# Expert feed-forward tile count cut to its bound, with a shorter index look-ahead, and token layer-norm output divided between two engines

A Trainium2 kernel in raw Bass, reviewed for correctness before it was run.

## The reference

~~~python
import numpy as np
import jax
import jax.numpy as jnp
def _softmax(x, axis=-1):
    return jax.nn.softmax(x, axis=axis)
def _gelu(x):
    return jax.nn.gelu(x, approximate=True)
def _silu(x):
    return jax.nn.silu(x)
def _sigmoid(x):
    return jax.nn.sigmoid(x)
def _layernorm(x, axis=-1, eps=1e-05):
    m = jnp.mean(x, axis=axis, keepdims=True)
    v = jnp.var(x, axis=axis, keepdims=True)
    return (x - m) / jnp.sqrt(v + eps)
def _scatter_add(tgt, idx, src, axis=0):
    return tgt.at[idx].add(src)
def _segment_sum(src, seg, n):
    return jax.ops.segment_sum(src, seg, n)
kernel_name = 'mk_metaformer_d1_conv_nhwc512_r4_652646'
def setup_inputs(seed: int=0):
    np.random.seed(seed)
    _w = jnp.asarray
    def _rec_inputs():
        import jax
        import jax.numpy as jnp
        _gk = jax.random.key(seed)
        x = -0.000125 + 0.9999 * jax.random.normal(jax.random.fold_in(_gk, 1), (1, 32, 128, 128), jnp.float32)
        return x
    x = _rec_inputs()
    def _L0_conv_setup():
        import jax, jax.numpy as jnp
        import numpy as np
        DZ = 32
        DC = 32
        B, L = (1, 128)
        def _ln(x, w, b, eps=1e-05):
            mu = jnp.mean(x, axis=-1, keepdims=True)
            var = jnp.mean(jnp.square(x - mu), axis=-1, keepdims=True)
            return (x - mu) * jax.lax.rsqrt(var + eps) * w + b
        def _lin(x, w, b):
            return x @ w + b
        key = jax.random.key(seed)
        ks = jax.random.split(key, 32)
        s_z = 1.0 / np.sqrt(DZ)
        s_c = 1.0 / np.sqrt(DC)
        d = {'z1': jax.random.normal(ks[0], (B, DZ, L, L), jnp.float32), 'z2': jax.random.normal(ks[1], (B, DZ, L, L), jnp.float32), 'z3': jax.random.normal(ks[2], (B, DZ, L, L), jnp.float32), 'ln1_w': jnp.ones((DZ,), jnp.float32), 'ln1_b': jnp.zeros((DZ,), jnp.float32), 'ln2_w': jnp.ones((DZ,), jnp.float32), 'ln2_b': jnp.zeros((DZ,), jnp.float32), 'ln3_w': jnp.ones((DZ,), jnp.float32), 'ln3_b': jnp.zeros((DZ,), jnp.float32), 'ln5_w': jnp.ones((DC,), jnp.float32), 'ln5_b': jnp.zeros((DC,), jnp.float32)}
        names = ['l1', 'l2', 'l3', 'l4', 'g1', 'g2', 'g3', 'g4']
        for i, n in enumerate(names):
            d[n + '_w'] = jax.random.normal(ks[3 + i], (DZ, DC), jnp.float32) * s_z
            d[n + '_b'] = jnp.zeros((DC,), jnp.float32)
        d['l5_w'] = jax.random.normal(ks[11], (DC, DZ), jnp.float32) * s_c
        d['l5_b'] = jnp.zeros((DZ,), jnp.float32)
        d['g5_w'] = jax.random.normal(ks[12], (DC, DZ), jnp.float32) * s_c
        d['g5_b'] = jnp.zeros((DZ,), jnp.float32)
        return d
    _L0_conv_all = _L0_conv_setup()
    _L0_conv_in = {k: v for k, v in _L0_conv_all.items() if k in ('z2', 'z3', 'ln1_w', 'ln1_b', 'ln2_w', 'ln2_b', 'ln3_w', 'ln3_b', 'ln5_w', 'ln5_b', 'l1_w', 'l1_b', 'l2_w', 'l2_b', 'l3_w', 'l3_b', 'l4_w', 'l4_b', 'l5_w', 'l5_b', 'g1_w', 'g1_b', 'g2_w', 'g2_b', 'g3_w', 'g3_b', 'g4_w', 'g4_b', 'g5_w', 'g5_b')}
    del _L0_conv_all
    def _L0_ffn_setup():
        import jax, jax.numpy as jnp
        import numpy as np
        B, S, H, E, K = (8, 512, 128, 8, 2)
        key = jax.random.key(seed)
        ks = jax.random.split(key, 6)
        scale = 1.0 / np.sqrt(H)
        return {'x': jax.random.normal(ks[0], (B, S, H), dtype=jnp.float32), 'W_g': jax.random.normal(ks[1], (H, E), dtype=jnp.float32) * scale, 'w1': jax.random.normal(ks[2], (E, H, 4 * H), dtype=jnp.float32) * scale, 'b1': jnp.zeros((E, 4 * H), dtype=jnp.float32), 'w2': jax.random.normal(ks[3], (E, 4 * H, H), dtype=jnp.float32) * (1.0 / np.sqrt(4 * H)), 'b2': jnp.zeros((E, H), dtype=jnp.float32)}
    _L0_ffn_all = _L0_ffn_setup()
    _L0_ffn_in = {k: v for k, v in _L0_ffn_all.items() if k in ('W_g', 'w1', 'b1', 'w2', 'b2')}
    del _L0_ffn_all
    return {'x': x, 'L0_conv_z2': _L0_conv_in['z2'], 'L0_conv_z3': _L0_conv_in['z3'], 'L0_conv_ln1_w': _L0_conv_in['ln1_w'], 'L0_conv_ln1_b': _L0_conv_in['ln1_b'], 'L0_conv_ln2_w': _L0_conv_in['ln2_w'], 'L0_conv_ln2_b': _L0_conv_in['ln2_b'], 'L0_conv_ln3_w': _L0_conv_in['ln3_w'], 'L0_conv_ln3_b': _L0_conv_in['ln3_b'], 'L0_conv_ln5_w': _L0_conv_in['ln5_w'], 'L0_conv_ln5_b': _L0_conv_in['ln5_b'], 'L0_conv_l1_w': _L0_conv_in['l1_w'], 'L0_conv_l1_b': _L0_conv_in['l1_b'], 'L0_conv_l2_w': _L0_conv_in['l2_w'], 'L0_conv_l2_b': _L0_conv_in['l2_b'], 'L0_conv_l3_w': _L0_conv_in['l3_w'], 'L0_conv_l3_b': _L0_conv_in['l3_b'], 'L0_conv_l4_w': _L0_conv_in['l4_w'], 'L0_conv_l4_b': _L0_conv_in['l4_b'], 'L0_conv_l5_w': _L0_conv_in['l5_w'], 'L0_conv_l5_b': _L0_conv_in['l5_b'], 'L0_conv_g1_w': _L0_conv_in['g1_w'], 'L0_conv_g1_b': _L0_conv_in['g1_b'], 'L0_conv_g2_w': _L0_conv_in['g2_w'], 'L0_conv_g2_b': _L0_conv_in['g2_b'], 'L0_conv_g3_w': _L0_conv_in['g3_w'], 'L0_conv_g3_b': _L0_conv_in['g3_b'], 'L0_conv_g4_w': _L0_conv_in['g4_w'], 'L0_conv_g4_b': _L0_conv_in['g4_b'], 'L0_conv_g5_w': _L0_conv_in['g5_w'], 'L0_conv_g5_b': _L0_conv_in['g5_b'], 'L0_ffn_W_g': _L0_ffn_in['W_g'], 'L0_ffn_w1': _L0_ffn_in['w1'], 'L0_ffn_b1': _L0_ffn_in['b1'], 'L0_ffn_w2': _L0_ffn_in['w2'], 'L0_ffn_b2': _L0_ffn_in['b2']}
def reference(x, L0_conv_z2, L0_conv_z3, L0_conv_ln1_w, L0_conv_ln1_b, L0_conv_ln2_w, L0_conv_ln2_b, L0_conv_ln3_w, L0_conv_ln3_b, L0_conv_ln5_w, L0_conv_ln5_b, L0_conv_l1_w, L0_conv_l1_b, L0_conv_l2_w, L0_conv_l2_b, L0_conv_l3_w, L0_conv_l3_b, L0_conv_l4_w, L0_conv_l4_b, L0_conv_l5_w, L0_conv_l5_b, L0_conv_g1_w, L0_conv_g1_b, L0_conv_g2_w, L0_conv_g2_b, L0_conv_g3_w, L0_conv_g3_b, L0_conv_g4_w, L0_conv_g4_b, L0_conv_g5_w, L0_conv_g5_b, L0_ffn_W_g, L0_ffn_w1, L0_ffn_b1, L0_ffn_w2, L0_ffn_b2):
    import jax
    import jax.numpy as jnp
    def _L0_conv_ref(z1, z2, z3, ln1_w, ln1_b, ln2_w, ln2_b, ln3_w, ln3_b, ln5_w, ln5_b, l1_w, l1_b, l2_w, l2_b, l3_w, l3_b, l4_w, l4_b, l5_w, l5_b, g1_w, g1_b, g2_w, g2_b, g3_w, g3_b, g4_w, g4_b, g5_w, g5_b):
        import jax, jax.numpy as jnp
        import numpy as np
        DZ = 32
        DC = 32
        B, L = (1, 128)
        def _ln(x, w, b, eps=1e-05):
            mu = jnp.mean(x, axis=-1, keepdims=True)
            var = jnp.mean(jnp.square(x - mu), axis=-1, keepdims=True)
            return (x - mu) * jax.lax.rsqrt(var + eps) * w + b
        def _lin(x, w, b):
            return x @ w + b
        a = _ln(jnp.transpose(z1, (0, 2, 3, 1)), ln1_w, ln1_b)
        b_ = _ln(jnp.transpose(z2, (0, 2, 3, 1)), ln2_w, ln2_b)
        c = _ln(jnp.transpose(z3, (0, 2, 3, 1)), ln3_w, ln3_b)
        r = a
        z12 = _lin(a, l1_w, l1_b) * jax.nn.sigmoid(_lin(a, g1_w, g1_b))
        z13 = _lin(a, l2_w, l2_b) * jax.nn.sigmoid(_lin(a, g2_w, g2_b))
        p2 = _lin(b_, l3_w, l3_b) * jax.nn.sigmoid(_lin(b_, g3_w, g3_b))
        p3 = _lin(c, l4_w, l4_b) * jax.nn.sigmoid(_lin(c, g4_w, g4_b))
        t1 = jnp.einsum('bikc,bkjc->bijc', p2, z12)
        t2 = jnp.einsum('bikc,bjkc->bjic', p3, z13)
        z = t1 + t2
        z = jax.nn.sigmoid(_lin(r, g5_w, g5_b)) * _lin(_ln(z, ln5_w, ln5_b), l5_w, l5_b)
        z = jax.nn.elu(z)
        return jnp.transpose(z, (0, 3, 1, 2))
    def _L0_ffn_ref(x, W_g, w1, b1, w2, b2):
        import jax, jax.numpy as jnp
        import numpy as np
        B, S, H, E, K = (8, 512, 128, 8, 2)
        logits = jnp.einsum('bsh,he->bse', jax.lax.stop_gradient(x), W_g)
        probs = jax.nn.softmax(logits, axis=-1)
        top_w, top_idx = jax.lax.top_k(probs, K)
        h = jnp.einsum('bsh,ehf->bsef', x, w1) + b1
        h = jax.nn.gelu(h, approximate=False)
        expert_out = jnp.einsum('bsef,efh->bseh', h, w2) + b2
        sel = jnp.take_along_axis(expert_out, top_idx[..., None], axis=2)
        out = jnp.einsum('bskh,bsk->bsh', sel, top_w)
        return out
    def _gn(v, G=32, eps=1e-05):
        B_, H_, W_, C_ = v.shape
        g = v.reshape(B_, H_, W_, G, C_ // G)
        m = jnp.mean(g, axis=(1, 2, 4), keepdims=True)
        s = jnp.var(g, axis=(1, 2, 4), keepdims=True)
        return ((g - m) / jnp.sqrt(s + eps)).reshape(v.shape)
    def _ln_c(v, eps=1e-06):
        m = jnp.mean(v, axis=-1, keepdims=True)
        s = jnp.var(v, axis=-1, keepdims=True)
        return (v - m) / jnp.sqrt(s + eps)
    def _ln_t(v, eps=1e-05):
        m = jnp.mean(v, axis=-1, keepdims=True)
        s = jnp.var(v, axis=-1, keepdims=True)
        return (v - m) / jnp.sqrt(s + eps)
    def _to_tokens(v):
        B_, H_, W_, C_ = v.shape
        return v.reshape(B_, H_ * W_, C_)
    def _from_tokens(t, like):
        return t.reshape(like.shape)
    x = x + _L0_conv_ref(_ln_c(x), L0_conv_z2, L0_conv_z3, L0_conv_ln1_w, L0_conv_ln1_b, L0_conv_ln2_w, L0_conv_ln2_b, L0_conv_ln3_w, L0_conv_ln3_b, L0_conv_ln5_w, L0_conv_ln5_b, L0_conv_l1_w, L0_conv_l1_b, L0_conv_l2_w, L0_conv_l2_b, L0_conv_l3_w, L0_conv_l3_b, L0_conv_l4_w, L0_conv_l4_b, L0_conv_l5_w, L0_conv_l5_b, L0_conv_g1_w, L0_conv_g1_b, L0_conv_g2_w, L0_conv_g2_b, L0_conv_g3_w, L0_conv_g3_b, L0_conv_g4_w, L0_conv_g4_b, L0_conv_g5_w, L0_conv_g5_b)
    t = _to_tokens(x)
    t = t + _L0_ffn_ref(_ln_t(t), L0_ffn_W_g, L0_ffn_w1, L0_ffn_b1, L0_ffn_w2, L0_ffn_b2)
    x = _from_tokens(t, x)
    return x
_drawn_inputs = setup_inputs
def setup_inputs(seed=0):
    import zlib
    import numpy as np
    out = dict(_drawn_inputs(seed))
    spreads = {'L0_conv_ln1_w': (1.0, 0.2),
     'L0_conv_ln1_b': (0.0, 0.1),
     'L0_conv_ln2_w': (1.0, 0.2),
     'L0_conv_ln2_b': (0.0, 0.1),
     'L0_conv_ln3_w': (1.0, 0.2),
     'L0_conv_ln3_b': (0.0, 0.1),
     'L0_conv_ln5_w': (1.0, 0.2),
     'L0_conv_ln5_b': (0.0, 0.1),
     'L0_conv_l1_b': (0.0, 0.1),
     'L0_conv_l2_b': (0.0, 0.1),
     'L0_conv_l3_b': (0.0, 0.1),
     'L0_conv_l4_b': (0.0, 0.1),
     'L0_conv_l5_b': (0.0, 0.1),
     'L0_conv_g1_b': (0.0, 0.387),
     'L0_conv_g2_b': (0.0, 0.441),
     'L0_conv_g3_b': (0.0, 0.406),
     'L0_conv_g4_b': (0.0, 0.519),
     'L0_conv_g5_b': (0.0, 0.385),
     'L0_ffn_b1': (0.0, 0.304),
     'L0_ffn_b2': (0.0, 0.1)}
    factors = {}
    for name, (base, spread) in spreads.items():
        noise = np.random.default_rng([zlib.crc32(name.encode()), seed]).standard_normal(out[name].shape)
        drawn = base * np.exp(spread * noise) if base else spread * noise
        out[name] = jnp.asarray(drawn.astype(out[name].dtype))
    for name, factor in factors.items():
        out[name] = (out[name] * factor).astype(out[name].dtype)
    return out
~~~

## The kernel before

This version passed the check below.

Parts that the change does not touch are left out, as marked.

~~~python
from contextlib import ExitStack
import concourse.bass as bass
from concourse import mybir
ALU = mybir.AluOpType
ACT = mybir.ActivationFunctionType
F32 = mybir.dt.float32
BF16 = mybir.dt.bfloat16
I32 = mybir.dt.int32
AX = mybir.AxisListType
P = 128
C = 32
Q = P // C
CH = P // Q
NCH = 4
SLOTS = 10
NA = 9
GROUPS = [(0, 5), (5, 7), (7, 9), (9, 10)]
E_ = 8
F = 512
K_ = F // P
TOP = 2
TILES = 72
ROWS_ = TILES + 4
AHEAD = 8
BODY = 8
RING = 8
EPS_C, EPS = 1e-6, 1e-5
def build(nc, x, z2, z3, conv_w, conv_b, ln_p, W_g, w1, b1, w2, b2, out):
    with ExitStack() as ctx:
        def sb(name, shape, dt=F32):
            return ctx.enter_context(nc.sbuf_tensor(name, shape, dt))
        def sem(name):
            return ctx.enter_context(nc.semaphore(name))
        bank = [ctx.enter_context(nc.psum_tensor(f"bank{i}", [P, 512], F32)) for i in range(8)]
        X = sb("X", [P, C, P])
        Z23 = sb("Z23", [P, 2, C, P])
        Z2, Z3 = Z23[:, 0], Z23[:, 1]
        ZA = sb("ZA", [P, C, P])
        ZB = sb("ZB", [P, C, P])
        ZD = sb("ZD", [P, P, C])
        p2T = sb("p2T", [P, C, P])
        p3T = sb("p3T", [P, C, P])
        z12, z13 = Z2, Z3
        R = sb("R", [P, SLOTS, Q, C])
        RS = sb("RS", [P, SLOTS, Q, C])
# ... lines 46 to 48 left out
        BD = sb("BD", [P, NA, Q, C])
# ... lines 50 to 55 left out
        BB = sb("BB", [96, P], BF16)
# ... lines 57 to 64 left out
        sg = sb("sg", [P, 2, 256])
        epsc = sb("epsc", [P, 1])
        onec = sb("onec", [P, 1])
        bn = sb("bn", [P, C, 6])
        st = sb("st", [P, 8, C])
        mu = sb("mu", [P, P])
        var = sb("var", [P, P])
        rsd = sb("rsd", [P, P])
        sig5 = ZA[:].rearrange("p a b -> p (a b)").rearrange("p (j c) -> p j c", c=C)
        Zt = ZB[:].rearrange("p a b -> p (a b)").rearrange("p (j c) -> p j c", c=C)
        T5 = p2T
        elu_b = p3T[:].rearrange("p a b -> p (a b)")[:, 0:2048].rearrange("p (k n f) -> p k n f", k=2, n=2)
        um, ue = elu_b[:, 0], elu_b[:, 1]
        PARTS = [(0, 8), (8, 16), (16, 24), (24, 28), (28, 32)]
        Z1_ACT = 24
        NZ = 16
        cen_bank = [0, 1, 4, 5, 6, 7]
        proj_bank = [6, 7, 4, 5]
        BIASES = [(5, 7, 6, 0), (7, 9, 6, 256), (9, 10, 7, 0), (4, 5, 7, 128), (0, 4, 5, 0)]
        NORM = [1, 2, 3, 0, 0]
        w1s = Z2.rearrange("p c j -> p (c j)")
        w2s = Z3.rearrange("p c j -> p (c j)")
        b1r = sb("b1r", [E_ * K_, P])
        b1T = sb("b1T", [P, E_ * K_])
        b2s = sb("b2s", [P, E_ * P])
        XL = ZB
        XT = p2T
        BH = p3T[:].rearrange("p a b -> p (a b)").bitcast(BF16).rearrange("p (r n) -> p r n", n=TOP * C)
        AW = sb("AW", [P, 2, TILES, TOP * C], BF16)
        count_r = ZDf.bitcast(BF16).rearrange("p (r n) -> p r n", n=TOP * C)
        wg = sb("wg", [P, E_])
# ... lines 96 to 104 left out
        M_ = sb("M_", [P, C * E_], BF16)
# ... lines 106 to 120 left out
        XTf = XT[:].rearrange("p c i -> p (c i)")
        xg = XTf[:, 0:1024].rearrange("p (n h) -> p n h", n=RING)
        xgT = sb("xgT", [P, 2, P])
        hs = XTf[:, 1024:2048].rearrange("p (n f) -> p n f", n=2)
        hg = XTf[:, 2048:3072].rearrange("p (n f) -> p n f", n=2)
        w1t = XTf[:, 3072:4096].rearrange("p (n f) -> p n f", n=2)
        in_tile = XTf.bitcast(BF16)[:, 0:TILES * TOP * C].rearrange("p (t n) -> p t n", t=TILES)
        ys = sb("ys", [P, RING, P])
        Y1, Y2 = p2T, p3T
        xrows = nc.dram_tensor("xrows", (C * P, P), F32)
        yrows = nc.dram_tensor("yrows", ((TOP * C + TILES) * P, P), F32)
        g_in = [sem(f"g_in{i}") for i in range(RING)]
        y_in = [sem(f"y_in{i}") for i in range(10)]
        sct = [sem(f"sct{i}") for i in range(RING)]
        s = {n: sem(n) for n in (
            "w_in xr_out tbn tst trs xln txl txlc lgt rt_ rex wk rank vmm aw_set ve idx_set te_set cst b1_in b1_turned b1_set count_set "
            "ftx fxc fw1 fm1 fad fge fm2 fy fsi fgi pool_go y_scaled y_sum fin").split()}
        s |= {n: sem(n) for n in (
            "wts_in ones_set r_zero diag_in lnp_in braw_in bd_in x_in z2a_in z2b_in z3_in "
            "consts lnb_set bd_set bias_mm bsum_set b_step bb_set rs_set mh_set "
            "cenz sqz varz lnz rnz zn z_one z_plus "
            "pr2 sg2 gate2 pr3 sg3 gate3 "
            "xbn xst xrs z1 z1a z1_bias amu acen asq avar ars anorm "
            "t1 t1c t1d pra sga gata g5mm g5s tz tzc tzd ein einc "
            "t5 t5c cen5 sq5 var5 ln5 rn5 norm5 pr5 u5 um5 ue5 y5 x2 out_done").split()}
        block = ctx.enter_context(nc.Block())
        x_v = x.rearrange("a c i j -> i (a c) j")
        out_v = out.rearrange("a c i j -> i (a c) j")
        def rsqrt(act, out, v, ready, count, done, before):
            act.preload_act_table_set("natural_log_exp_and_others")
            act.wait_ge(s[ready], count)
            act.activation(out, v, ACT.Ln).then_inc(s[done], 1)
            act.wait_ge(s[done], before + 1)
            act.activation(out, out, ACT.Exp, scale=-0.5).then_inc(s[done], 1)
        def z1(eng, a, b, signal):
            eng.wait_ge(s["xrs"], 2)
            for c in range(a, b):
                eng.tensor_scalar(ZA[:, c, :], X[:, c, :], st[:, 2, c:c + 1], st[:, 6, c:c + 1],
                                  ALU.subtract, ALU.mult).then_inc(s[signal], 1)
        def elu_exp(act, n):
            act.wait_ge(s["um5"], n + 1)
            if n >= 2:
                act.wait_ge(s["y5"], n - 1)
            act.activation(ue[:, n % 2, :], um[:, n % 2, :], ACT.Exp).then_inc(s["ue5"], 1)
        def elu_add(dve, n):
            U = sig5[:, 16 * n:16 * n + 16, :].rearrange("p j c -> p (j c)")
            dve.wait_ge(s["ue5"], n + 1)
            dve.scalar_tensor_tensor(U, ue[:, n % 2, :], -1.0, U, ALU.add, ALU.max).then_inc(s["y5"], 1)
        def x_add(pool, n):
            pool.wait_ge(s["y5"], n + 1)
            xs = X[:, :, 16 * n:16 * n + 16].rearrange("p c j -> p j c")
            pool.tensor_tensor(xs, xs, sig5[:, 16 * n:16 * n + 16, :], ALU.add).then_inc(s["x2"], 1)
        def row_stats(dve, eps, tag, base):
            me, mo, ve, vo = bn[:, :, 1], bn[:, :, 4], bn[:, :, 2], bn[:, :, 5]
            dve.tensor_tensor(st[:, 0, :], me, mo, ALU.add).then_inc(s[tag], 1)
            dve.tensor_tensor(st[:, 1, :], me, mo, ALU.subtract).then_inc(s[tag], 1)
            dve.tensor_tensor(st[:, 3, :], ve, vo, ALU.add).then_inc(s[tag], 1)
            dve.wait_ge(s[tag], base + 3)
            dve.tensor_scalar(st[:, 2, :], st[:, 0, :], 0.5, None, ALU.mult)
            dve.scalar_tensor_tensor(st[:, 4, :], st[:, 1, :], 0.25, st[:, 1, :], ALU.mult, ALU.mult)\
                .then_inc(s[tag], 1)
            dve.tensor_scalar(st[:, 7, :], st[:, 3, :], 1.0 / P, eps, ALU.mult, ALU.add).then_inc(s[tag], 1)
            dve.wait_ge(s[tag], base + 5)
            dve.tensor_tensor(st[:, 5, :], st[:, 7, :], st[:, 4, :], ALU.add).then_inc(s[tag], 1)
        def past(eng, signal, r, n):
            if not isinstance(r, int) or BODY * r + n > 0:
                eng.wait_ge(signal, BODY * r + n)
        expert_of = {}
        def load_experts(eng, r, quad):
            _, vals = nc.values_load_multi_w_load_instructions(
                tile_e[0:1, bass.ds(BODY * r + 4 * quad, 4)], engines=(eng.engine,), min_val=0, max_val=E_ - 1,
                skip_runtime_bounds_check_because="the table's entries are a count of 0 to 8, cut at 7")
            for n, v in enumerate(vals):
                expert_of[4 * quad + n] = v
        def tiles(eng, experts, *stages):
            def body(r, first):
                for n in range(first, BODY):
                    if experts and n == 0:
                        load_experts(eng, r, 0)
                    if experts and n >= 0 and n % 4 == 1:
                        load_experts(eng, r, n // 4 + 1)
                    for stage, ahead in stages:
                        if not isinstance(r, int) or 0 <= BODY * r + n + ahead < TILES:
                            stage(r, n + ahead)
            if experts:
                load_experts(eng, 0, 0)
            body(0, -AHEAD)
            with eng.Fori(1, TILES // BODY - 1) as r:
                body(r, 0)
            body(TILES // BODY - 1, 0)
        def busy_work(pe, n, slots=4):
            for _ in range(n):
                pe.matmul(bank[3][:, 0:slots * P], blk[:], RS[:, 0:slots].rearrange("p s q c -> p (s q c)"),
                          start=True, stop=True)
        def logits(pe, n):
            pe.wait_ge(s["txlc"], n + 1)
            for c in range(4 * n, 4 * n + 4):
                mm = pe.matmul(bank[6][:, c * E_:(c + 1) * E_], XT[:, c, :], wg[:], start=True, stop=True)
            mm.then_inc(s["lgt"], 1)
        @block.sync
        def _(sp):
            for h in range(0, C, C // 2):
                for q in range(Q):
                    sp.dma_start(Z2[q * C:(q + 1) * C, h:h + C // 2, :], z2[0, :, q * C + h:q * C + h + C // 2, :])\
                        .then_inc(s["z2b_in" if h else "z2a_in"], 16)
            sp.wait_ge(s["r_zero"], 2)
            for q in range(Q):
                sp.dma_start(R[q * C:(q + 1) * C, :, q, :], conv_w).then_inc(s["diag_in"], 16)
            for q in range(Q):
                sp.dma_start(lnp[q * C:(q + 1) * C, :, :], ln_p).then_inc(s["lnp_in"], 16)
            sp.dma_start(braw[:, :], conv_b[NA, :].partition_broadcast(96)).then_inc(s["braw_in"], 16)
            sp.dma_start(X[:, :, :], x_v).then_inc(s["x_in"], 16)
            for q in range(Q):
                sp.dma_start(Z3[q * C:(q + 1) * C, :, :], z3[0, :, q * C:(q + 1) * C, :]).then_inc(s["z3_in"], 16)
            for q in range(Q):
                sp.dma_start(BD[q * C:(q + 1) * C, :, q, :], conv_b[0:NA, :].partition_broadcast(C))\
                    .then_inc(s["bd_in"], 16)
            sp.dma_start(b1r[:], b1.rearrange("e (k f) -> (e k) f", k=K_)).then_inc(s["b1_in"], 16)
            sp.dma_start(wg[:], W_g).then_inc(s["w_in"], 16)
            sp.dma_start(b2s[:], b2.rearrange("e h -> (e h)").partition_broadcast(P)).then_inc(s["w_in"], 16)
            sp.wait_ge(s["ein"], 8)
            sp.dma_start(w1s.rearrange("p (e f) -> p e f", e=E_), w1.rearrange("e h f -> h e f")).then_inc(s["w_in"], 16)
            sp.dma_start(w2s.rearrange("p (e k h) -> p e k h", e=E_, h=P), w2.rearrange("e (k p) h -> p e k h", p=P))\
                .then_inc(s["w_in"], 16)
            xr = xrows.ap().rearrange("(c i) j -> i c j", i=P)
            for n in range(4):
                sp.wait_ge(s["xln"], 8 * n + 8)
                sp.dma_start(xr[:, 8 * n:8 * n + 8, :], XL[:, 8 * n:8 * n + 8, :]).then_inc(s["xr_out"], 16)
            for u in range(RING):
                sp.wait_ge(sct[u], 16 * (TILES // RING))
            yr = yrows.ap()[0:TOP * C * P, :].rearrange("(k c i) j -> k i c j", k=TOP, i=P)
            for n, (a, b) in enumerate(PARTS):
                for k, Y in reversed(list(enumerate((Y1, Y2)))):
                    sp.dma_start(Y[:, a:b, :], yr[k][:, a:b, :]).then_inc(y_in[2 * n + k], 16)
            for n, (a, b) in enumerate(PARTS):
                sp.wait_ge(s["fin"], n + 1)
                sp.dma_start(out_v[:, a:b, :], X[:, a:b, :]).then_inc(s["out_done"], 16)
            sp.wait_ge(s["out_done"], 16 * len(PARTS))
        @block.gpsimd
        def _(pool):
            pool.memset(ident[:], 0.0).then_inc(s["ones_set"], 1)
            pool.wait_ge(s["ones_set"], 1)
            pool.affine_select(out=ident[:], in_=ident[:], compare_op=ALU.not_equal, fill=1.0, base=0,
                               pattern=[[-1, P]], channel_multiplier=1).then_inc(s["ones_set"], 1)
            pool.memset(onec[:], 1.0).then_inc(s["z_one"], 1)
            pool.memset(lower[:], 1.0).then_inc(s["cst"], 1)
            pool.wait_ge(s["cst"], 1)
            pool.affine_select(out=lower[:], in_=lower[:], compare_op=ALU.is_gt, fill=0.0, base=0,
                               pattern=[[1, P]], channel_multiplier=-1).then_inc(s["cst"], 1)
            imp = dict(allow_small_or_imprecise_dtypes=True)
            pool.iota(iota_w[:], pattern=[[1, P]], base=0, channel_multiplier=0, **imp).then_inc(s["cst"], 1)
            pool.iota(iota_p[:], pattern=[[0, 1]], base=0, channel_multiplier=1, **imp).then_inc(s["cst"], 1)
            pool.iota(spare[:], pattern=[[P, TILES]], base=(TOP * C + 1) * P, channel_multiplier=1, **imp)\
                .then_inc(s["cst"], 1)
            pool.iota(cnum[:], pattern=[[1, TOP * C]], base=1, channel_multiplier=0, **imp).then_inc(s["cst"], 1)
            pool.iota(w8[:], pattern=[[-1, E_]], base=E_, channel_multiplier=0, **imp).then_inc(s["cst"], 1)
            pool.iota(thr[:], pattern=[[P, C]], base=0, channel_multiplier=0, **imp).then_inc(s["cst"], 1)
            bs = bsum
            pool.wait_ge(s["bsum_set"], 1)
            pool.tensor_copy(bhi[:], bs).then_inc(s["b_step"], 1)
            pool.wait_ge(s["b_step"], 1)
            pool.tensor_tensor(bs, bs, bhi[:], ALU.subtract).then_inc(s["b_step"], 1)
            pool.wait_ge(s["b_step"], 2)
            pool.tensor_copy(bmid[:], bs).then_inc(s["b_step"], 1)
            pool.wait_ge(s["b_step"], 3)
            pool.tensor_tensor(bs, bs, bmid[:], ALU.subtract).then_inc(s["b_step"], 1)
            pool.wait_ge(s["z_one"], 1)
            for g in range(NZ):
# ... lines 289 to 291 left out
            for k in range(NCH):
                d = slice(k * CH, (k + 1) * CH)
                pool.wait_ge(s["amu"], 2 * k + 2)
                pool.tensor_tensor(ZA[:, :, d], ZA[:, :, d], mu[:, d].unsqueeze(1).to_broadcast([P, C, CH]),
                                   ALU.subtract).then_inc(s["acen"], 1)
            pool.wait_ge(s["acen"], NCH)
            pool.wait_ge(s["ars"], 2)
            pool.wait_ge(s["bb_set"], 3)
            for k in range(NCH):
                d = slice(k * CH, (k + 1) * CH)
                pool.tensor_tensor(ZD[:, d, :], ZA[:, :, d].rearrange("p c j -> p j c"),
                                   rsd[:, d].unsqueeze(2).to_broadcast([P, CH, C]), ALU.mult).then_inc(s["anorm"], 1)
            for n in range(7):
                x_add(pool, n)
            pool.wait_ge(s["ein"], 8)
            pool.iota(count_r, pattern=[[1, P], [0, TOP * C]], base=0, channel_multiplier=0, **imp)\
                .then_inc(s["count_set"], 1)
            def gather(r, n):
                pool.wait_ge(s["fgi"], BODY * r + n + 1)
                past(pool, s["ftx"], r, n - RING + 1)
                pool.sem_inc(s["pool_go"], 1)
                pool.indirect_dma_start(out=xg[:, n % RING, :], out_offset=None, in_=xrows.ap(),
                                        in_offset=bass.IndirectOffsetOnAxis(ap=gix[:, n % RING, :], axis=0))\
                    .then_inc(g_in[n % RING], 16)
            def scatter(r, n):
                pool.wait_ge(s["fsi"], BODY * r + n + 1)
                pool.wait_ge(s["fy"], BODY * r + n + 1)
                pool.sem_inc(s["pool_go"], 1)
                pool.indirect_dma_start(out=yrows.ap(), in_=ys[:, n % RING, :], in_offset=None,
                                        out_offset=bass.IndirectOffsetOnAxis(ap=six[:, n % RING, :], axis=0))\
                    .then_inc(sct[n % RING], 16)
            pool.wait_ge(s["xr_out"], 64)
            tiles(pool, False, (gather, AHEAD - 1), (scatter, 0))
        @block.tensor
        def _(pe):
            def centre(g):
                pe.wait_ge(s["z2a_in" if g < 4 else "z2b_in" if g < 8 else "z3_in"], 64)
                if g == 3:
                    pe.wait_ge(s["bsum_set"], 1)
                    pe.wait_ge(s["rs_set"], 5)
                if g >= 6:
                    pe.wait_ge(s["zn"], g - 5)
                pe.matmul(bank[cen_bank[g % 6]][:, :], cen[:], Z23[:, g // 8, 4 * (g % 8):4 * (g % 8) + 4, :]
                          .rearrange("p i j -> p (i j)"), start=True, stop=True).then_inc(s["cenz"], 1)
            pe.wait_ge(s["consts"], 1)
            centre(0)
            centre(1)
            centre(2)
# ... lines 340 to 353 left out
            def proj(z, tag, a, m, before):
                if before + m >= 4:
                    pe.wait_ge(s["gate2"], min(16, before + m - 3))
                    if before + m - 3 > 16:
                        pe.wait_ge(s["gate3"], before + m - 3 - 16)
# ... lines 359 to 371 left out
            def t1(k):
                pe.wait_ge(s["anorm"], k + 1)
                for h in range(2):
                    n = 2 * k + h
                    if n >= 2:
                        pe.wait_ge(s["t1c" if n % 2 == 0 else "t1d"], n // 2)
                    for v in range(4):
                        j0 = (4 * n + v) * 4
# ... lines 380 to 382 left out
            for k in range(NCH):
                t1(k)
            pe.wait_ge(s["b1_in"], 16)
            pe.wait_ge(s["t1c"], 4)
            pe.transpose(bank[0][:, 0:E_ * K_], b1r[:], ident[0:E_ * K_, 0:E_ * K_]).then_inc(s["b1_turned"], 1)
            for n in range(C):
                pe.wait_ge(s["t1c" if n // 4 % 2 == 0 else "t1d"], n // 8 + 1)
                if n >= 4:
                    pe.wait_ge(s["gata"], n - 3)
# ... lines 392 to 405 left out
            for n in range(-2, 8):
                if n < 6:
                    t = n + 2
                    if t >= 2:
                        pe.wait_ge(s["tzc" if t % 2 == 0 else "tzd"], t // 2)
                    else:
                        pe.wait_ge(s["b1_set"], 1)
                    for v in range(4):
                        mm = pe.transpose(bank[t % 2][:, v * P:(v + 1) * P], z13[:, 4 * t + v, :], ident[:])
                    mm.then_inc(s["tz"], 1)
                if n >= 0:
                    pe.wait_ge(s["tzc" if n % 2 == 0 else "tzd"], n // 2 + 1)
                    if n >= 4:
                        pe.wait_ge(s["einc"], n - 3)
# ... lines 420 to 425 left out
            def t5(n):
                pe.wait_ge(s["t5c"] if n else s["einc"], n if n else 8)
                for v in range(4):
                    mm = pe.transpose(bank[0][:, v * P:(v + 1) * P],
# ... lines 430 to 446 left out
                    pe.wait_ge(s["u5"], n - 1)
                o = bank[6 + n % 2]
                pe.wait_ge(s["bb_set"], 3)
                pe.matmul(o[:, :], pick3[:], BB[:, :].unsqueeze(1).to_broadcast([96, 4, P]),
                          start=True, stop=False)
                for v in range(4):
                    mm = pe.matmul(o[:, v * P:(v + 1) * P], T5[:, 4 * n + v, :], RS[:, 9].rearrange("p q c -> p (q c)"),
                                   start=False, stop=(v == 3))
                mm.then_inc(s["pr5"], 1)
            for n in range(-2, 9):
                for stage, ahead in ((t5, 2), (centre5, 1), (var5, 0), (proj5, -1)):
                    if 0 <= n + ahead < 8:
                        stage(n + ahead)
            busy_work(pe, 14)
            for n in range(8):
                pe.wait_ge(s["xln"], 4 * n + 4)
                if n >= 2:
                    pe.wait_ge(s["txlc"], n - 1)
                for v in range(4):
                    mm = pe.transpose(bank[4 + n % 2][:, v * P:(v + 1) * P], XL[:, 4 * n + v, :], ident[:])
                mm.then_inc(s["txl"], 1)
                busy_work(pe, 1, 1)
                if n == 0:
                    pe.wait_ge(s["w_in"], 64)
                else:
                    logits(pe, n - 1)
            logits(pe, 7)
            pe.wait_ge(s["wk"], 1)
            pe.wait_ge(s["mh_set"], 14)
            pe.matmul(bank[7][:, 0:256], lower[:], M_[:], start=True, stop=True)
            pe.matmul(bank[7][:, 256:512], ones[:], M_[:], start=True, stop=True).then_inc(s["rank"], 1)
            for n in range(TOP * C):
                if n % 16 == 0:
                    pe.wait_ge(s["aw_set"], 1)
                    pe.wait_ge(s["vmm"], 3 + n // 16)
                mm = pe.matmul(bank[0][:, 0:2 * TILES], BH[:, :, n], AW[:, :, :, n].rearrange("p a t -> p (a t)"),
                               start=(n == 0), stop=(n == TOP * C - 1))
            mm.then_inc(s["ve"], 1)
            pe.wait_ge(s["te_set"], 5)
            def x_turn(r, n):
                pe.wait_ge(g_in[n % RING], 16 * (BODY // RING * r + n // RING + 1))
                past(pe, s["fxc"], r, n - 1)
                pe.transpose(bank[n % 2][:, 0:P], xg[:, n % RING, :], ident[:]).then_inc(s["ftx"], 1)
            def up(r, n):
                pe.wait_ge(s["fxc"], BODY * r + n + 1)
                past(pe, s["fad"], r, n - 1)
                pe.wait_ge(s["fw1"], BODY * r + n + 1)
                for k in range(K_):
                    mm = pe.matmul(bank[2 + n % 2][:, k * P:(k + 1) * P], w1t[:, n % 2, k * P:(k + 1) * P],
                                   xgT[:, n % 2, :], start=True, stop=True)
                mm.then_inc(s["fm1"], 1)
            def down(r, n):
                e = expert_of[n]
                pe.wait_ge(s["fge"], BODY * r + n + 1)
                past(pe, s["fy"], r, n - 1)
                for k in range(K_):
# ... lines 503 to 507 left out
        def _(act):
# ... lines 509 to 542 left out
            for m in range(16):
                sigma("2", m, 0)
                if m < (C - Z1_ACT) // 2:
                    act.wait_ge(s["z1_bias"], 1)
                    for c in range(Z1_ACT + 2 * m, Z1_ACT + 2 * m + 2):
                        act.activation(ZA[:, c, :], X[:, c, :], ACT.Identity, scale=st[:, 6, c:c + 1],
                                       bias=st[:, 4, c:c + 1]).then_inc(s["z1a"], 1)
                if m in (6, 8, 10, 12):
                    k = m // 2 - 3
# ... lines 552 to 559 left out
            for n in range(0, 8, 2):
                t1_copy(n)
            act.wait_ge(s["b1_turned"], 1)
            act.activation(b1T[:], bank[0][:, 0:E_ * K_], ACT.Copy).then_inc(s["b1_set"], 1)
            for n in range(C):
                act.wait_ge(s["pra"], n + 1)
# ... lines 566 to 639 left out
        def _(dve):
# ... lines 641 to 662 left out
            for g in range(3):
                dve.tensor_scalar(blkd[:, g, :], blk[:], ldif[:, g:g + 1], None, ALU.mult).then_inc(s["lnb_set"], 1)
            dve.wait_ge(s["diag_in"], 64)
            dve.tensor_scalar(RS[:, NA], R[:, NA], lnp[:, 3, 0:1], None, ALU.mult).then_inc(s["rs_set"], 1)
            dve.wait_ge(s["braw_in"], 16)
            for n, (a, b, bk, col) in enumerate(BIASES):
# ... lines 669 to 678 left out
            for g in range(NZ):
                dve.wait_ge(s["rnz"], g + 1)
                dve.tensor_tensor(Z23[:, g // 8, 4 * (g % 8):4 * (g % 8) + 4, :].rearrange("p i j -> p (i j)"),
                                  bank[cen_bank[g % 6]][:, :], rn[:, g % 2, :], ALU.mult).then_inc(s["zn"], 1)
                if 2 <= g < 10:
                    if g == 2:
# ... lines 685 to 714 left out
            for m in range(16):
# ... lines 716 to 718 left out
                if m in (2, 4, 6, 8):
# ... lines 720 to 725 left out
                    dve.wait_ge(s["amu"], 2 * k + 1)
                    dve.tensor_scalar(mu[:, d], mu[:, d], 1.0 / C, None, ALU.mult).then_inc(s["amu"], 1)
                if m in (9, 11, 13, 15):
                    k = (m - 9) // 2
# ... lines 730 to 733 left out
                    dve.wait_ge(s["avar"], 2 * k + 1)
                    dve.tensor_scalar(var[:, d], var[:, d], 1.0 / C, EPS, ALU.mult, ALU.add).then_inc(s["avar"], 1)
            for m in range(16):
                gate(p3T, "3", m)
# ... lines 738 to 741 left out
            for n in range(C):
                dve.wait_ge(s["sga"], n + 1)
                dve.tensor_tensor(
                    Z23[:, :, :, 4 * n:4 * n + 4].rearrange("p h c j -> p h j c"),
                    bank[proj_bank[n % 4]][:, :].rearrange("p (h t j c) -> p h t j c", h=2, t=2, c=C)[:, :, 0],
                    sg[:, n % 2, :].rearrange("p (h j c) -> p h j c", h=2, c=C), ALU.mult).then_inc(s["gata"], 1)
            for n in range(1, 8, 2):
                dve.wait_ge(s["tz"], n + 1)
                dve.tensor_copy(ZDf[:, 512 * n:512 * n + 512], bank[1][:, :]).then_inc(s["tzd"], 1)
            def norm5(n):
                dve.wait_ge(s["rn5"], n + 1)
                dve.tensor_tensor(T5[:, 4 * n:4 * n + 4, :].rearrange("p a b -> p (a b)"), bank[1 + n % 3][:, :],
                                  rn[:, n % 2, :], ALU.mult).then_inc(s["norm5"], 1)
            def elu_u(n):
                dve.wait_ge(s["pr5"], n + 1)
# ... lines 757 to 759 left out
                U = sig5[:, 16 * n:16 * n + 16, :].rearrange("p j c -> p (j c)")
                dve.tensor_tensor(U, bank[6 + n % 2][:, :], U, ALU.mult).then_inc(s["u5"], 1)
                dve.wait_ge(s["u5"], n + 1)
                dve.tensor_scalar(um[:, n % 2, :], U, 0.0, None, ALU.min).then_inc(s["um5"], 1)
            for n in range(0, 10):
                if n < 8:
                    norm5(n)
                if 0 <= n - 1 < 8:
                    elu_u(n - 1)
                if 0 <= n - 2 < 8:
                    elu_add(dve, n - 2)
            x_add(dve, 7)
            dve.wait_ge(s["x2"], 8)
            for c in range(C):
                dve.bn_stats(bn[:, c, :], X[:, c, :]).then_inc(s["tbn"], 1)
            dve.wait_ge(s["tbn"], C)
            row_stats(dve, EPS, "tst", 0)
            dve.wait_ge(s["trs"], 2)
            for c in range(C):
                dve.tensor_scalar(XL[:, c, :], X[:, c, :], st[:, 2, c:c + 1], st[:, 6, c:c + 1],
                                  ALU.subtract, ALU.mult).then_inc(s["xln"], 1)
            done = [0]
            def step(ins):
                ins.then_inc(s["rt_"], 1)
                done[0] += 1
                dve.wait_ge(s["rt_"], done[0])
            def ce(k):
                return rt[:, k, :].rearrange("p (c e) -> p c e", e=E_)
            def over_e(v):
                return v.unsqueeze(2).to_broadcast([P, C, E_])
            def over_c(v):
                return v.unsqueeze(1).to_broadcast([P, C, E_])
            dve.wait_ge(s["cst"], 8)
            dve.wait_ge(s["lgt"], 8)
            L = bank[6][:, 0:256].rearrange("p (c e) -> p c e", e=E_)
            step(dve.tensor_reduce(rs_[:, 0, :], L, AX.X, ALU.max))
            step(dve.tensor_tensor(ce(0), L, over_e(rs_[:, 0, :]), ALU.subtract))
            dve.wait_ge(s["rex"], 1)
            step(dve.tensor_reduce(rs_[:, 1, :], ce(1), AX.X, ALU.add))
            step(dve.reciprocal(rs_[:, 2, :], rs_[:, 1, :]))
            step(dve.tensor_tensor(ce(2), ce(1), over_e(rs_[:, 2, :]), ALU.mult))
            for k in range(TOP):
# ... lines 802 to 807 left out
                if k + 1 < TOP:
                    step(dve.scalar_tensor_tensor(ce(3), hot, -2.0, src, ALU.mult, ALU.add))
            dve.tensor_tensor(M_[:], rt[:, 4, :], rt[:, 5, :], ALU.add).then_inc(s["wk"], 1)
            dve.wait_ge(s["rank"], 1)
            ec = [rt[:, k, :].rearrange("p (e c) -> p e c", c=C) for k in range(12)]
            step(dve.tensor_copy(ec[6], bank[7][:, 256:512].rearrange("p (c e) -> p e c", e=E_)))
# ... lines 814 to 833 left out
            def same(out, what, count, n):
                return dve.tensor_tensor(out, what.unsqueeze(1).to_broadcast([P, count, n]),
                                         count_r[:, 0:count, 0:n], ALU.is_equal)
            dve.wait_ge(s["count_set"], 1)
            same(in_tile, slota[:, 0, :], TILES, n2).then_inc(s["vmm"], 1)
            dve.wait_ge(s["vmm"], 1)
            dve.tensor_tensor(AW[:, 0], in_tile, cnum[:].unsqueeze(1).to_broadcast([P, TILES, n2]), ALU.mult)\
                .then_inc(s["vmm"], 1)
            for g in range(4):
                n = slice(g * n2 // 4, (g + 1) * n2 // 4)
                same(BH[:, :, n], slota[:, 1, n], P, n2 // 4).then_inc(s["vmm"], 1)
            dve.tensor_tensor(te, re_[:, 2, :].unsqueeze(1).to_broadcast([P, ROWS_, E_]),
                              iota_w[:, 0:ROWS_].unsqueeze(2).to_broadcast([P, ROWS_, E_]), ALU.is_le)\
                .then_inc(s["te_set"], 1)
            dve.wait_ge(s["te_set"], 1)
            dve.tensor_reduce(tef[:], te, AX.X, ALU.add).then_inc(s["te_set"], 1)
            dve.wait_ge(s["te_set"], 2)
            dve.tensor_scalar(tile_e[:], tef[:], float(E_ - 1), None, ALU.min).then_inc(s["te_set"], 1)
            dve.wait_ge(s["ve"], 1)
            step(dve.tensor_copy(vt[:, 0, :], bank[0][:, TILES:2 * TILES]))
            step(dve.scalar_tensor_tensor(vt[:, 1, :], bank[0][:, 0:TILES], float(P), vt[:, 0, :], ALU.mult, ALU.add))
            step(dve.scalar_tensor_tensor(vt[:, 2, :], vt[:, 1, :], float(P), spare[:], ALU.is_lt, ALU.mult))
            step(dve.tensor_scalar(vt[:, 3, :], vt[:, 1, :], -float(P), None, ALU.add))
            dve.tensor_tensor(idx[:, 1, :], vt[:, 3, :], vt[:, 2, :], ALU.add).then_inc(s["te_set"], 1)
            step(dve.tensor_scalar(vt[:, 5, :], vt[:, 3, :], 0.0, None, ALU.max))
            step(dve.tensor_scalar(vt[:, 4, :], vt[:, 5, :], float(C * P), -float(C * P), ALU.is_ge, ALU.mult))
            dve.tensor_tensor(idx[:, 0, :], vt[:, 5, :], vt[:, 4, :], ALU.add).then_inc(s["te_set"], 1)
            dve.wait_ge(s["te_set"], 5)
            dve.wait_ge(s["w_in"], 64)
            def gather_index(r, n):
                if not isinstance(r, int) or BODY * r + n >= RING:
                    dve.wait_ge(g_in[n % RING], 16 * (BODY // RING * r + n // RING))
                dve.tensor_copy(gix[:, n % RING, :], idx[:, 0, bass.ds(BODY * r + n, 1)]).then_inc(s["fgi"], 1)
            def scatter_index(r, n):
                if not isinstance(r, int) or BODY * r + n >= RING:
                    dve.wait_ge(sct[n % RING], 16 * (BODY // RING * r + n // RING))
                dve.tensor_copy(six[:, n % RING, :], idx[:, 1, bass.ds(BODY * r + n, 1)]).then_inc(s["fsi"], 1)
            def x_copy(r, n):
                dve.wait_ge(s["ftx"], BODY * r + n + 1)
                past(dve, s["fm1"], r, n - 1)
                dve.tensor_copy(xgT[:, n % 2, :], bank[n % 2][:, 0:P]).then_inc(s["fxc"], 1)
            def add_b1(r, n):
                e = expert_of[n]
                dve.wait_ge(s["fm1"], BODY * r + n + 1)
                past(dve, s["fge"], r, n - 1)
                dve.tensor_tensor(hs[:, n % 2, :].rearrange("p (k t) -> p k t", k=K_),
# ... lines 880 to 882 left out
            def add_b2(r, n):
                e = expert_of[n]
                dve.wait_ge(s["fm2"], BODY * r + n + 1)
                dve.tensor_tensor(ys[:, n % RING, :], bank[6 + n % 2][:, 0:P], b2s[:, bass.ds(e * P, P)], ALU.add)\
                    .then_inc(s["fy"], 1)
            tiles(dve, True, (gather_index, AHEAD), (x_copy, 2), (add_b1, 1), (scatter_index, 0), (add_b2, 0))
            for n, (a, b) in enumerate(PARTS):
                dve.wait_ge(y_in[2 * n], 16)
                for c in range(a, b):
                    dve.scalar_tensor_tensor(X[:, c, :], Y1[:, c, :], prob[:, 0, c:c + 1], X[:, c, :],
                                             ALU.mult, ALU.add).then_inc(s["y_sum"], 1)
                dve.wait_ge(s["y_sum"], b)
                dve.wait_ge(s["y_scaled"], b)
                dve.tensor_tensor(X[:, a:b, :], X[:, a:b, :], Y2[:, a:b, :], ALU.add).then_inc(s["fin"], 1)
def kernel(**inputs):
# ... lines 898 to 912 left out
    for name, a in arrays.items():
        a = np.ascontiguousarray(a)
        feeds[f"in_{name}"] = a
        args.append(nc.dram_tensor(f"in_{name}", a.shape, mybir.dt.from_np(a.dtype), kind="ExternalInput").ap())
    args.append(nc.dram_tensor("out", (1, C, P, P), F32, kind="ExternalOutput").ap())
# ... lines 918 to 921 left out
~~~

## The change

The routed feed-forward needs at most 64 full tiles plus one partial tile for each of seven further experts. The tile count therefore becomes `TOP * C + E_ - 1`, the last loop body is allowed to be short, and index preparation runs seven tiles ahead so that the rolled loop stays inside the table. The token layer-norm is also shared: the vector engine normalises channels 0 to 23 and GpSimd normalises 24 to 31. A new semaphore, `xlp`, tells the transposes and the row store when GpSimd's channels are ready.

~~~diff
--- before.py
+++ after.py
@@ -18,12 +18,13 @@
 E_ = 8
 F = 512
 K_ = F // P
 TOP = 2
-TILES = 72
-ROWS_ = TILES + 4
-AHEAD = 8
 BODY = 8
+TILES = TOP * C + E_ - 1
+BODIES = -(-TILES // BODY)
+ROWS_ = BODIES * BODY + 4
+AHEAD = 7
 RING = 8
 EPS_C, EPS = 1e-6, 1e-5
 def build(nc, x, z2, z3, conv_w, conv_b, ln_p, W_g, w1, b1, w2, b2, out):
     with ExitStack() as ctx:
@@ -76,8 +77,9 @@
         elu_b = p3T[:].rearrange("p a b -> p (a b)")[:, 0:2048].rearrange("p (k n f) -> p k n f", k=2, n=2)
         um, ue = elu_b[:, 0], elu_b[:, 1]
         PARTS = [(0, 8), (8, 16), (16, 24), (24, 28), (28, 32)]
         Z1_ACT = 24
+        XL_POOL = 24
         NZ = 16
         cen_bank = [0, 1, 4, 5, 6, 7]
         proj_bank = [6, 7, 4, 5]
         BIASES = [(5, 7, 6, 0), (7, 9, 6, 256), (9, 10, 7, 0), (4, 5, 7, 128), (0, 4, 5, 0)]
@@ -132,9 +134,9 @@
         g_in = [sem(f"g_in{i}") for i in range(RING)]
         y_in = [sem(f"y_in{i}") for i in range(10)]
         sct = [sem(f"sct{i}") for i in range(RING)]
         s = {n: sem(n) for n in (
-            "w_in xr_out tbn tst trs xln txl txlc lgt rt_ rex wk rank vmm aw_set ve idx_set te_set cst b1_in b1_turned b1_set count_set "
+            "w_in xr_out tbn tst trs xln xlp txl txlc lgt rt_ rex wk rank vmm aw_set ve idx_set te_set cst b1_in b1_turned b1_set count_set "
             "ftx fxc fw1 fm1 fad fge fm2 fy fsi fgi pool_go y_scaled y_sum fin").split()}
         s |= {n: sem(n) for n in (
             "wts_in ones_set r_zero diag_in lnp_in braw_in bd_in x_in z2a_in z2b_in z3_in "
             "consts lnb_set bd_set bias_mm bsum_set b_step bb_set rs_set mh_set "
@@ -155,8 +157,12 @@
         def z1(eng, a, b, signal):
             eng.wait_ge(s["xrs"], 2)
             for c in range(a, b):
                 eng.tensor_scalar(ZA[:, c, :], X[:, c, :], st[:, 2, c:c + 1], st[:, 6, c:c + 1],
+                                  ALU.subtract, ALU.mult).then_inc(s[signal], 1)
+        def xl(eng, a, b, signal):
+            for c in range(a, b):
+                eng.tensor_scalar(XL[:, c, :], X[:, c, :], st[:, 2, c:c + 1], st[:, 6, c:c + 1],
                                   ALU.subtract, ALU.mult).then_inc(s[signal], 1)
         def elu_exp(act, n):
             act.wait_ge(s["um5"], n + 1)
             if n >= 2:
@@ -193,9 +199,9 @@
             for n, v in enumerate(vals):
                 expert_of[4 * quad + n] = v
         def tiles(eng, experts, *stages):
             def body(r, first):
-                for n in range(first, BODY):
+                for n in range(first, BODY if not isinstance(r, int) else min(BODY, TILES - BODY * r)):
                     if experts and n == 0:
                         load_experts(eng, r, 0)
                     if experts and n >= 0 and n % 4 == 1:
                         load_experts(eng, r, n // 4 + 1)
@@ -204,11 +210,11 @@
                             stage(r, n + ahead)
             if experts:
                 load_experts(eng, 0, 0)
             body(0, -AHEAD)
-            with eng.Fori(1, TILES // BODY - 1) as r:
+            with eng.Fori(1, BODIES - 1) as r:
                 body(r, 0)
-            body(TILES // BODY - 1, 0)
+            body(BODIES - 1, 0)
         def busy_work(pe, n, slots=4):
             for _ in range(n):
                 pe.matmul(bank[3][:, 0:slots * P], blk[:], RS[:, 0:slots].rearrange("p s q c -> p (s q c)"),
                           start=True, stop=True)
@@ -243,12 +249,15 @@
             sp.dma_start(w2s.rearrange("p (e k h) -> p e k h", e=E_, h=P), w2.rearrange("e (k p) h -> p e k h", p=P))\
                 .then_inc(s["w_in"], 16)
             xr = xrows.ap().rearrange("(c i) j -> i c j", i=P)
             for n in range(4):
-                sp.wait_ge(s["xln"], 8 * n + 8)
+                if 8 * n < XL_POOL:
+                    sp.wait_ge(s["xln"], 8 * n + 8)
+                else:
+                    sp.wait_ge(s["xlp"], 8 * n + 8 - XL_POOL)
                 sp.dma_start(xr[:, 8 * n:8 * n + 8, :], XL[:, 8 * n:8 * n + 8, :]).then_inc(s["xr_out"], 16)
             for u in range(RING):
-                sp.wait_ge(sct[u], 16 * (TILES // RING))
+                sp.wait_ge(sct[u], 16 * -(-(TILES - u) // RING))
             yr = yrows.ap()[0:TOP * C * P, :].rearrange("(k c i) j -> k i c j", k=TOP, i=P)
             for n, (a, b) in enumerate(PARTS):
                 for k, Y in reversed(list(enumerate((Y1, Y2)))):
                     sp.dma_start(Y[:, a:b, :], yr[k][:, a:b, :]).then_inc(y_in[2 * n + k], 16)
@@ -305,8 +314,10 @@
                 x_add(pool, n)
             pool.wait_ge(s["ein"], 8)
             pool.iota(count_r, pattern=[[1, P], [0, TOP * C]], base=0, channel_multiplier=0, **imp)\
                 .then_inc(s["count_set"], 1)
+            pool.wait_ge(s["trs"], 2)
+            xl(pool, XL_POOL, C, "xlp")
             def gather(r, n):
                 pool.wait_ge(s["fgi"], BODY * r + n + 1)
                 past(pool, s["ftx"], r, n - RING + 1)
                 pool.sem_inc(s["pool_go"], 1)
@@ -320,9 +331,9 @@
                 pool.indirect_dma_start(out=yrows.ap(), in_=ys[:, n % RING, :], in_offset=None,
                                         out_offset=bass.IndirectOffsetOnAxis(ap=six[:, n % RING, :], axis=0))\
                     .then_inc(sct[n % RING], 16)
             pool.wait_ge(s["xr_out"], 64)
-            tiles(pool, False, (gather, AHEAD - 1), (scatter, 0))
+            tiles(pool, False, (gather, AHEAD), (scatter, 0))
         @block.tensor
         def _(pe):
             def centre(g):
                 pe.wait_ge(s["z2a_in" if g < 4 else "z2b_in" if g < 8 else "z3_in"], 64)
@@ -458,9 +469,12 @@
                     if 0 <= n + ahead < 8:
                         stage(n + ahead)
             busy_work(pe, 14)
             for n in range(8):
-                pe.wait_ge(s["xln"], 4 * n + 4)
+                if 4 * n < XL_POOL:
+                    pe.wait_ge(s["xln"], 4 * n + 4)
+                else:
+                    pe.wait_ge(s["xlp"], 4 * n + 4 - XL_POOL)
                 if n >= 2:
                     pe.wait_ge(s["txlc"], n - 1)
                 for v in range(4):
                     mm = pe.transpose(bank[4 + n % 2][:, v * P:(v + 1) * P], XL[:, 4 * n + v, :], ident[:])
@@ -774,11 +788,9 @@
                 dve.bn_stats(bn[:, c, :], X[:, c, :]).then_inc(s["tbn"], 1)
             dve.wait_ge(s["tbn"], C)
             row_stats(dve, EPS, "tst", 0)
             dve.wait_ge(s["trs"], 2)
-            for c in range(C):
-                dve.tensor_scalar(XL[:, c, :], X[:, c, :], st[:, 2, c:c + 1], st[:, 6, c:c + 1],
-                                  ALU.subtract, ALU.mult).then_inc(s["xln"], 1)
+            xl(dve, 0, XL_POOL, "xln")
             done = [0]
             def step(ins):
                 ins.then_inc(s["rt_"], 1)
                 done[0] += 1
~~~

## The check

The check is the build for the chip, then a run in the instruction-level simulator with its race detector on. The run must end, and the outputs must be finite and agree with the reference within bounds. The ways it can end:

A. it passes
B. a data race: two accesses to the same memory (SBUF, PSUM or DRAM) that nothing orders, a PSUM bank conflict among them
C. a semaphore race: a wait that different increments can meet, or an increment or clear that is not ordered with a wait and can change what the wait sees
D. deadlock or hang: instructions wait on each other for ever, whether the build finds the cycle, the simulator stops, or the run times out
E. NaN or inf turns up in an output or on the way
F. wrong values: finite, but they differ from the reference by more than the check allows
G. a read of memory that was never written or still holds another tile's data, or an access out of bounds
H. the build refuses the kernel: no space, an operand or instruction that the hardware rules do not allow, or a check of the builder such as low-precision accumulation
I. the chip stops the program with an error

## The review, before the run

**Tile bound.** There are 64·128 = 8192 assignments over 8 experts. The sum of ceil(count/128) is at most 64 + 8·127/128, so at most 71 whole tiles. `TILES` = 71, `BODIES = -(-TILES // BODY)` = 9 and `ROWS_` = 76, the old value. No assignment can be left without a tile.

**Loop trips.** `Fori(1, BODIES - 1)` covers r = 1..7, where the tile guard is skipped. The largest tile reached there is 56 + 7 + 7 = 70, which is inside `idx`. A look-ahead of 8 would have reached 71, so `AHEAD = 7` is needed.
- The last body runs n = 0..6. A stage with look-ahead a reaches tile 70 at n = 6 − a, and the guard stops it after that.
- The expert load at n = 5 of the last body reads `tile_e` 72..75, inside 76 entries that `te` and `tef` fill.

**Rings.** Only `gather_index` moves, from 8 ahead to 7; `gather` stays at 7.
- `gather_index(t)` waits `g_in[t%8] >= 16*(t//8)`, so gather t−8 has finished before `gix` is overwritten. Each `g_in` has one DMA in flight.
- `gather(t)` still waits `ftx >= t-7` before reusing `xg`.
- Pool step n now needs the first instruction of vector step n. Pool's previous `scatter(n-1)` already needed `fy >= n`, the end of vector step n−1. That first instruction waits only on gather n−1, so no cycle appears.
- `ys` and `six` are still guarded by `scatter_index`, on scatter t−8.

**Final scatter wait.** `16 * -(-(TILES - u) // RING)` gives 144 for u = 0..6 and 128 for u = 7. Residue 7 has tiles 7..63, which is eight tiles, so the counts match.

**Shapes that follow `TILES`.**
- `bank[0][:, 0:2 * TILES]` is 142 columns, within one bank.
- `in_tile` is 4544 bf16, inside `XTf`.
- The spare index peaks at 64·128 + 70·128 + 127 = 135·128 − 1, the last row of `yrows`.

**`xln` and `xlp` counts.** The vector engine raises `xln` to 24 and Pool raises `xlp` to 8. PE waits `xln` 4..24 for n = 0..5, then `xlp` 4 and 8. The row store waits `xln` 8, 16, 24, then `xlp` 8. All are reachable. A left-out wait for `xln` at 32 would hang, but the visible readers of `XL` are these two and both were changed.

**Pool writing `XL`.** `XL` is `ZB`, which also holds `Zt`; channels 24..31 overlay `Zt` j = 96..127. The late PE transposes of `Zt` precede `pr5`. The vector engine waits on `pr5` before its statistics, those raise `tst`, ScalarE then raises `trs`, and Pool does `pool.wait_ge(s["trs"], 2)`. The write is ordered.

**Pool reading `X`.** The vector engine waits `x2 >= 8` before `bn_stats`, so every `x_add` is behind `trs`, the vector engine's `x_add(dve, 7)` included. `X` is next written after `y_in`. Those loads are issued by sync, which already waited `xlp >= 8`.

**Pool reading `st`.** This deserves the least trust. `st[:, 6]` is signalled by `trs`. `st[:, 2]` is written by `dve.tensor_scalar(st[:, 2, :], ...)` with no increment of its own, and another engine now reads it. Later vector instructions raise `tst` and lead to `trs`. The Trainium skill's page on PSUM describes the vector queue as strict FIFO, so a later completion covers this write. The version before relied on the same cover for its own read of `st[:, 2]`, and it passed.

**Deadlock around the split.** Pool issues `x_add` 0..6 before waiting on `trs`, and runs `xl` before waiting `xr_out >= 64`. Neither wait depends on a later Pool instruction.

**Operands and numerics.** The GpSimd `tensor_scalar` uses only SBUF operands, fp32, with two fp32 [P, 1] scalars and the same subtract and multiply. Routing and values should be unchanged. One added semaphore leaves the total near 138.

Chances: A 87%, B 5%, C 1%, D 3%, E 0.5%, F 1%, G 1%, H 1%, I 0.5%.

Forecast: A

## The result

The version passed the check.

## An earlier try

An earlier version of this change deadlocked:

~~~text
DeadlockException: Deadlock detected!
simulate(): machine quiescent with 13 timeline(s) still parked — deadlock:
  core 0 I-1469: parked on DeviceAcquire { device: Engine { engine: PE, component: WAIT_STAGE }, role: OTHER, parts: DeviceParts { mask: 65535, mode: 0 } }
  core 0 I-1469: parked on SemWait { wait: SyncWait { sync_type: semaphore, id: 100, ant_name: Some("g_in0"), wait_mode: sem_ge_imm, wait_value: Some(16), wait_reg: None }, receive_overhead_ns: 29 }
  core 0 I-1471: parked on DeviceAcquire { device: Engine { engine: PE, component: WAIT_STAGE }, role: OTHER, parts: DeviceParts { mask: 65535, mode: 0 } }
  core 0 I-1473: parked on DeviceAcquire { device: Engine { engine: PE, component: WAIT_STAGE }, role: OTHER, parts: DeviceParts { mask: 65535, mode: 0 } }
  core 0 I-222: parked on SemWait { wait: SyncWait { sync_type: semaphore, id: 127, ant_name: Some("xr_out"), wait_mode: sem_ge_imm, wait_value: Some(64), wait_reg: None }, receive_overhead_ns: 8 }
  core 0 I-3107: parked on SemWait { wait: SyncWait { sync_type: semaphore, id: 154, ant_name: Some("fad"), wait_mode: sem_ge_imm, wait_value: Some(1), wait_reg: None }, receive_overhead_ns: 8 }
[cut]
~~~

From that version to this one:

~~~diff
--- before.py
+++ after.py
@@ -244,19 +244,22 @@
             sp.dma_start(b1r[:], b1.rearrange("e (k f) -> (e k) f", k=K_)).then_inc(s["b1_in"], 16)
             sp.dma_start(wg[:], W_g).then_inc(s["w_in"], 16)
             sp.dma_start(b2s[:], b2.rearrange("e h -> (e h)").partition_broadcast(P)).then_inc(s["w_in"], 16)
             sp.wait_ge(s["ein"], 8)
             sp.dma_start(w1s.rearrange("p (e f) -> p e f", e=E_), w1.rearrange("e h f -> h e f")).then_inc(s["w_in"], 16)
             sp.dma_start(w2s.rearrange("p (e k h) -> p e k h", e=E_, h=P), w2.rearrange("e (k p) h -> p e k h", p=P))\
                 .then_inc(s["w_in"], 16)
             xr = xrows.ap().rearrange("(c i) j -> i c j", i=P)
             for n in range(4):
-                sp.wait_ge(s["xln"], 8 * n + 8)
+                if 8 * n < XL_POOL:
+                    sp.wait_ge(s["xln"], 8 * n + 8)
+                else:
+                    sp.wait_ge(s["xlp"], 8 * n + 8 - XL_POOL)
                 sp.dma_start(xr[:, 8 * n:8 * n + 8, :], XL[:, 8 * n:8 * n + 8, :]).then_inc(s["xr_out"], 16)
             for u in range(RING):
                 sp.wait_ge(sct[u], 16 * -(-(TILES - u) // RING))
             yr = yrows.ap()[0:TOP * C * P, :].rearrange("(k c i) j -> k i c j", k=TOP, i=P)
             for n, (a, b) in enumerate(PARTS):
                 for k, Y in reversed(list(enumerate((Y1, Y2)))):
                     sp.dma_start(Y[:, a:b, :], yr[k][:, a:b, :]).then_inc(y_in[2 * n + k], 16)
             for n, (a, b) in enumerate(PARTS):
                 sp.wait_ge(s["fin"], n + 1)
~~~

## Which parts matter

Each of these was run through the same check:

- the change without its part at lines 208 to 250 (from `with eng.Fori(1, TILES // BODY - 1) as r:`) of the kernel before: deadlocked ("DeadlockException: Deadlock detected! / simulate(): machine quiescent with 13 timeline(s) still parked — deadlock: /   core 0 I-1523: parked on DeviceAcquire { device: Engine { engine: PE, component: WAIT_STAGE }, role: OTHER, parts: DeviceParts { mask: 65535, mode: 0 } }")
- the change without its part at lines 462 to 780 (from `pe.wait_ge(s["xln"], 4 * n + 4)`) of the kernel before: failed with a data race ("RaceCondition: Single-core race (core 0) / WRITE(ZB) without proper synchronization with prior op WRITE(ZB) which is Pool instruction #53, but this WRITE is only synchronized with Pool instructions through #51. / Prior Instruction I-212 :  PL TensorScalarPtr wait:S[trs]>=2 out=[dt.float32@ZB_set+3072:[[4096, 128], [1, 128]]] in=[dt.float32@X_set+3072:[[4096, 128], [1, 128]], dt.float32@st_set+88:[[256, 128], [1, 1]], dt.float32@st_set+216:[[256, 128], [1, 1]]] op0=AluOpType.subtract reverse0=False op1=AluOpType.mult reverse1=False apply_transpose=False i")

## Why

The riskiest place is the division of `XL` between two engines, and the runs bear on it directly. The vector engine's `xl(dve, 0, XL_POOL, "xln")` raises `xln` to 24. Pool's `xl(pool, XL_POOL, C, "xlp")` raises `xlp` to 8. Every reader therefore has to wait on the semaphore of the engine that wrote its channels.

**The row store.** For n = 0..2, sync waits `xln` at 8, 16 and 24. For n = 3 it waits `xlp` at 8. The earlier try differs from the passing version only in this wait. There sync's fourth trip ran `sp.wait_ge(s["xln"], 8 * n + 8)` with the value 32, and nothing raises `xln` past 24.
- Sync raises `xr_out` after that wait, so it stops at 3·16 = 48.
- Pool reaches `pool.wait_ge(s["xr_out"], 64)` before its first gather. The dump shows a wait on `xr_out` for 64.
- PE waits in `x_turn` for the gather that Pool has not issued. The dump shows `g_in0` waiting for 16.

This is a count that no engine can reach, with the other engines queued behind it. Sync's own parked line is not in the printed part of the dump, but the one-hunk difference settles the cause.

**One writer per channel.** The run without the part at lines 462 to 780 left the vector engine writing all 32 channels while Pool wrote 24 to 31. The detector named Pool's write at `ZB_set+3072`. Since 3072 = 24·128, that is channel 24, the first one both engines write. With `xl(dve, 0, XL_POOL, "xln")` the ranges do not meet. The same part holds PE's change to `xlp`, so this run does not test that wait alone. By the counts, PE waiting for `xln` at 28 would hang at n = 6 (not run).

**Pool's start.** `pool.wait_ge(s["trs"], 2)` comes after the vector engine's statistics, and those come after `dve.wait_ge(s["x2"], 8)`. Every `x_add` is thus behind it. The old contents of `ZB`, `Zt`, were read by PE before `pr5`, which the vector engine waits for earlier. The race message prints this wait as `S[trs]>=2` and shows the two scalars at `st_set+88` and `st_set+216`, which are st[2, 24] and st[6, 24]. Dropping the wait was not run.

**The tile count.** 8192 assignments over 8 experts need at most floor(64 + 8·127/128) = 71 tiles, so `TILES` = 71 is enough for any routing. `BODIES` is 9. The rolled loop covers r = 1..7 and reaches at most tile 56 + 7 + 7 = 70. With `AHEAD` left at 8 it would reach column 71 of a table of 71 tiles (not run).

**The scatter count.** Residues 0..6 get nine scatters and residue 7 gets eight. `sp.wait_ge(sct[u], 16 * -(-(TILES - u) // RING))` therefore asks 144 or 128. A rounded-up count for every residue would ask 144 of `sct[7]`, which ends at 128, and sync would never go on (not run). A rounded-down count would let sync read `yrows` before the ninth scatter of seven residues had landed (not run).

**What stays unsettled.** The run without lines 208 to 250 deadlocked. That part holds the loop limits, the row-store wait and the scatter wait together. The store wait alone is known to hang, so this run does not show that the loop limits are needed. By the code, 71 // 8 = 8 would end the loop with tile 63 scattered and tiles 64 to 70 not. The passing run supports the tile arithmetic for one set of inputs; the bound for other routings rests on the count above.

## On a chip

The simulator pass does not show that the split saves time. The Trainium skill's page on VectorE: DVE Perf Modes reports stale same-engine reads with no semaphore between consecutive instructions; `st[:, 2]` has no increment of its own, but later vector instructions follow it before `trs`, so the code makes that unlikely here. No chip run is shown.

## The review in hindsight

The forecast was right. The deciding step was the count under "`xln` and `xlp` counts", which set 24 and 8 against each wait of PE and sync. Its sentence "A left-out wait for `xln` at 32 would hang" names exactly what the earlier try did: sync kept a wait for 32 while the vector engine stopped at 24.

The review gave its lowest trust to the unsignalled write of `st[:, 2]`. It closed that with queue order, and the passing run with the detector on agrees. The runs that failed lay elsewhere, in the row-store wait and in the two writers of one channel range. The review had counted the first. It treated the disjoint ranges as given, saying that the vector engine takes `xln` to 24 and Pool takes `xlp` to 8, and that holds in the code.

One comparison is loose: "relied on the same cover for its own read" likens a read on the same engine to a read on another. Here `trs`, together with the vector queue's order, covers the new reader, so nothing depends on the likeness.

## What to carry to other kernels

When a loop is divided between two engines, list every wait on the old semaphore and recompute each against the new top count, and move it to the new engine's semaphore where that engine writes the data the wait guards; one wait left at the old total stalled sync, and Pool and PE behind it. Change the old writer's range together with the new writer's start, or both engines write the same slices. When a tile count stops being a multiple of the ring size, work out the final wait for each ring slot separately, because the slots no longer get equal numbers of increments.
